# A change to a kernel

A Trainium2 kernel in Tile. Each change is traced through the code before it is run; then its result is given, and at the end why.

## The inputs

From the reference program:

~~~python
kernel_name = 'mk_conv_preact_d2_conv_nhwc96_29db72'
~~~

The reference program's inputs, by name, type and shape:

~~~text
x: float32 [1, 64, 64, 96]
L0_conv_in_proj_w: float32 [96, 384]
L0_conv_conv_w: float32 [192, 1, 3, 3]
L0_conv_conv_b: float32 [192]
L0_conv_x_proj_w: float32 [192, 38]
L0_conv_dt_proj_w: float32 [6, 192]
L0_conv_dt_proj_b: float32 [192]
L0_conv_A_log: float32 [192, 16]
L0_conv_D_skip: float32 [192]
L0_conv_out_proj_w: float32 [192, 96]
L0_conv_ln_g: float32 [192]
L0_conv_ln_b: float32 [192]
L1_conv_W_in: float32 [384, 96]
L1_conv_conv_w: float32 [192, 3]
L1_conv_conv_b: float32 [192]
L1_conv_W_x: float32 [38, 192]
L1_conv_W_dt: float32 [192, 6]
L1_conv_b_dt: float32 [192]
L1_conv_A_log: float32 [192, 16]
L1_conv_D: float32 [192]
L1_conv_W_out: float32 [96, 192]
~~~

## The kernel

This version passes the check below. Parts that the changes do not touch are left out, as marked.

~~~python
from contextlib import ExitStack
import numpy as np
import concourse.bass as bass
import concourse.tile as tile
from concourse import mybir
from concourse._compat import with_exitstack
from concourse.masks import make_identity
F32 = mybir.dt.float32
AF = mybir.ActivationFunctionType
ALU = mybir.AluOpType
PSUM = bass.MemoryType.PSUM
DRAM = bass.MemoryType.DRAM
H = W = 64
L = H * W
C = 96
DI = 192
NS = 16
R = 6
E = R + 2 * NS
P = 128
HALF = DI - P
GRP = 3
NB = 512
NCH = L // NB
CH = 1024
NSC = L // CH
GN_EPS = 1e-5
LN_EPS = 1e-5
UNITS = ([(n,) for n in range(NS)], [(n, n + NS // 2) for n in range(NS // 2)])
A_COL = (0, NS)
CB, DTB, DSK, LNG, LNB, ALOG = 0, 2, 4, 6, 8, 10
NVEC = ALOG + NS + NS // 2
def _log1p_coefficients(degree=9):
    cheb, poly = np.polynomial.chebyshev, np.polynomial.polynomial
    nodes = np.cos((np.arange(degree + 1) + 0.5) * np.pi / (degree + 1))
    at = (nodes + 1) / 2
    in_x = cheb.cheb2poly(cheb.chebfit(nodes, np.log1p(at) / at, degree))
    out = np.zeros(1)
    for a in in_x[::-1]:
        out = poly.polyadd(poly.polymul(out, [-1.0, 2.0]), [a])
    return [float(a) for a in out]
LOG1P = _log1p_coefficients()
WCLASS = ((0, 1, 160), (1, 2, 80), (2, 4, 56), (4, 16, 32))
DIRS = 4
WT = 192
WIN = WCLASS[0][2]
GONE = -105.0
def _log1p_quadratics(degree=8):
    cheb, poly = np.polynomial.chebyshev, np.polynomial.polynomial
    nodes = np.cos((np.arange(degree + 1) + 0.5) * np.pi / (degree + 1))
    at = (nodes + 1) / 2
    in_x = cheb.cheb2poly(cheb.chebfit(nodes, np.log1p(at) / at, degree))
    p = np.zeros(1)
    for a in in_x[::-1]:
        p = poly.polyadd(poly.polymul(p, [-1.0, 2.0]), [a])
    roots = [z for z in poly.polyroots(p) if z.imag > 0]
    assert len(roots) == degree // 2
    return float(p[-1]), [(-float(z.real), float(z.imag) ** 2) for z in roots]
LOG1P_S, LOG1P_Q = _log1p_quadratics()
def free(ap, *dims, at=0):
    return bass.AP(ap.tensor, ap.offset + at, [list(ap.ap[0]), *(list(d) for d in dims)])
def window_classes(t):
    found, at = [], 0
    for lo, hi, steps in WCLASS:
        hi = min(hi, NS // (1 + t))
        found.append((lo, hi - lo, steps, at))
        at += (hi - lo) * DIRS * steps
    return found, at
def reverse(ap):
    part, (step, n) = ap.ap
    return bass.AP(ap.tensor, ap.offset + (n - 1) * step, [list(part), [-step, n]])
def group_norm_scale(nc, sb, ps, grp, stats, name):
    mv = sb.tile([C, 2], F32, name=f"mv_{name}")
    nc.vector.bn_aggr(mv, stats)
    mean, dev, rstd = (sb.tile([C, 1], F32, name=f"{x}_{name}") for x in ("mean", "dev", "rstd"))
    p0 = ps.tile([C, 1], F32, tag="gn", name=f"gn0_{name}")
    nc.tensor.matmul(p0, grp, mv[:, 0:1], start=True, stop=True)
    nc.vector.tensor_scalar(mean, p0, 1.0 / GRP, None, ALU.mult)
    nc.vector.tensor_sub(dev, mv[:, 0:1], mean)
    nc.vector.scalar_tensor_tensor(dev, dev, dev, mv[:, 1:2], ALU.mult, ALU.add)
    p1 = ps.tile([C, 1], F32, tag="gn", name=f"gn1_{name}")
    nc.tensor.matmul(p1, grp, dev, start=True, stop=True)
    nc.vector.tensor_scalar(rstd, p1, 1.0 / GRP, GN_EPS, ALU.mult, ALU.add)
    nc.scalar.activation(rstd, rstd, AF.Sqrt)
    nc.vector.reciprocal(rstd, rstd)
    return mean, rstd
def load_layer(nc, sb, vec, w_z, w_x, dt_w, w_out, name):
    lay = {}
    lay["vec"] = sb.tile([P, NVEC], F32, name=f"vec_{name}")
    nc.sync.dma_start(lay["vec"], vec)
    lay["A"] = sb.tile([P, NVEC - ALOG], F32, name=f"A_{name}")
    nc.scalar.activation(lay["A"], lay["vec"][:, ALOG:], AF.Exp)
    nc.vector.tensor_scalar(lay["A"], lay["A"], -1.0, None, ALU.mult)
    lay["w_z"] = sb.tile([C, 2, P], F32, name=f"wz_{name}")
    nc.scalar.dma_start(lay["w_z"], w_z)
    lay["dt_w"] = sb.tile([R, 2, P], F32, name=f"dtw_{name}")
    nc.scalar.dma_start(lay["dt_w"], dt_w)
    for key, src, n in (("w_x", w_x, E), ("w_out", w_out, C)):
        lay[key] = [
            sb.tile([P, n], F32, name=f"{key}0_{name}"),
            sb.tile([HALF, n], F32, name=f"{key}1_{name}"),
        ]
        nc.sync.dma_start(lay[key][0], src[0:P])
        nc.sync.dma_start(lay[key][1], src[P:DI])
    return lay
def over_inner(nc, out, w, rhs0, rhs1):
    nc.tensor.matmul(out, w[0], rhs0, start=True, stop=False)
    nc.tensor.matmul(out, w[1], rhs1, start=False, stop=True)
def conv_in(nc, lay, u, sb, ps, w_in, conv_w, taps, shifted, dbl, name):
    wi = sb.tile([C, 2 * P], F32, name=f"wi_{name}")
    nc.sync.dma_start(wi, w_in)
    cw = sb.tile([C, taps, 2 * P], F32, name=f"cw_{name}")
    nc.scalar.dma_start(
        cw.rearrange("p k d -> p (k d)"),
        conv_w.rearrange("o k d -> o (k d)").to_broadcast([C, taps * 2 * P]),
    )
    for k in range(taps):
        nc.vector.tensor_mul(cw[:, k, :], cw[:, k, :], wi)
    for c in range(NCH):
        col = bass.ts(c, NB)
        for t in range(2):
            pc = ps.tile([P, NB], F32, tag="conv", bufs=3, name=f"pc_{name}_{c}_{t}")
            for k in range(taps):
                nc.tensor.matmul(
                    pc, cw[:, k, t * P : (t + 1) * P], shifted(c, k),
                    start=(k == 0), stop=(k == taps - 1),
                )
            nc.scalar.activation(
                u[:, t, col], pc, AF.Silu, bias=lay["vec"][:, CB + t : CB + t + 1]
            )
        pd = ps.tile([E, NB], F32, tag="dbl", bufs=2, name=f"pd_{name}_{c}")
        over_inner(nc, pd, lay["w_x"], u[:, 0, col], u[0:HALF, 1, col])
        nc.vector.tensor_copy(dbl[:, col], pd)
def make_dt(nc, tc, lay, t, dt, dbl_dram, name):
    bias = lay["vec"][:, DTB + t : DTB + t + 1]
    with tc.tile_pool(name=f"dt_{name}", bufs=2) as sb, tc.tile_pool(
        name=f"dtp_{name}", bufs=2, space=PSUM
    ) as ps:
        for c in range(NCH):
            col = bass.ts(c, NB)
            low = sb.tile([R, NB], F32, tag="low", name=f"low_{name}_{c}")
            nc.sync.dma_start(low, dbl_dram[0:R, col])
            pv = ps.tile([P, NB], F32, tag="pv", name=f"pv_{name}_{c}")
            nc.tensor.matmul(pv, lay["dt_w"][:, t, :], low, start=True, stop=True)
            e = sb.tile([P, NB], F32, tag="e", name=f"e_{name}_{c}")
            nc.scalar.activation(e, pv, AF.Abs, bias=bias)
            nc.scalar.activation(e, e, AF.Exp, scale=-1.0)
            nc.vector.tensor_scalar(dt[:, col], pv, bias, 0.0, ALU.add, ALU.max)
            p = sb.tile([P, NB], F32, tag="p", name=f"p_{name}_{c}")
            nc.vector.tensor_scalar(p, e, LOG1P[-1], None, ALU.mult)
            for a in LOG1P[-2::-1]:
                nc.vector.scalar_tensor_tensor(p, p, a, e, ALU.add, ALU.mult)
            nc.vector.tensor_add(dt[:, col], dt[:, col], p)
def load_states(nc, out, dbl_dram, first, states, c):
    share = P // len(states)
    for i, n in enumerate(states):
        row = dbl_dram[first + n : first + n + 1, bass.ts(c, CH)]
        nc.sync.dma_start(out[i * share : (i + 1) * share, :], row.to_broadcast([share, CH]))
def scan_tile(nc, lay, t, dt, w, gates, dbl_dram, fold, gate_bias, y, pools, name):
    units = UNITS[t]
    for ui, states in enumerate(units):
        a = lay["A"][:, A_COL[t] + ui : A_COL[t] + ui + 1]
        tag = f"{name}_{ui}"
        b, cc, da = [], [], []
        for c in range(NSC):
            b.append(pools["B"].tile([P, CH], F32, tag="B", name=f"B_{tag}_{c}"))
            load_states(nc, b[c], dbl_dram, R, states, c)
            cc.append(pools["C"].tile([P, CH], F32, tag="C", name=f"C_{tag}_{c}"))
            load_states(nc, cc[c], dbl_dram, R + NS, states, c)
            da.append(pools["dA"].tile([P, CH], F32, tag="dA", name=f"dA_{tag}_{c}"))
            nc.scalar.activation(da[c], dt[:, bass.ts(c, CH)], AF.Exp, scale=a)
        for gi, (backward, cum) in enumerate(gates):
            start = ui == 0 and gi == 0
            stop = ui == len(units) - 1 and gi == len(gates) - 1
            carry = 0.0
            for c in range(NSC)[:: -1 if backward else 1]:
                col = bass.ts(c, CH)
                if gi == 0:
                    nc.vector.tensor_mul(b[c], b[c], w[:, col])
                if cum is None:
                    f, into = b[c], b[c]
                else:
                    into = pools["g"].tile([P, CH], F32, tag="g", name=f"g_{tag}_{gi}_{c}")
                    nc.scalar.activation(into, cum[:, col], AF.Sigmoid, scale=a, bias=gate_bias)
                    nc.vector.tensor_mul(into, into, b[c])
                    f = into
                h = pools["h"].tile([P, CH], F32, tag="h", name=f"h_{tag}_{gi}_{c}")
                if backward:
                    nc.vector.tensor_tensor_scan(
                        reverse(h), reverse(da[c]), reverse(f), carry, ALU.mult, ALU.add
                    )
                    carry = h[:, 0:1]
                else:
                    nc.vector.tensor_tensor_scan(h, da[c], f, carry, ALU.mult, ALU.add)
                    carry = h[:, CH - 1 : CH]
                nc.vector.tensor_mul(into, h, cc[c])
                for k in range(CH // NB):
                    nc.tensor.matmul(
                        y[:, c * CH + k * NB : c * CH + (k + 1) * NB],
                        fold[t], into[:, bass.ts(k, NB)], start=start, stop=stop,
                    )
def layer0_front(nc, tc, out, keep, k, x, xT_dram, name):
    pad = out.tile([C, H + 2, W + 2], F32, name=f"pad{name}")
    nc.gpsimd.memset(pad, 0.0)
    norm = keep.tile([C, 2], F32, name=f"norm0{name}")
    with tc.tile_pool(name=f"front{name}", bufs=1) as sb, tc.tile_pool(
        name=f"frontp{name}", bufs=1, space=PSUM
    ) as ps:
        xt = sb.tile([P, L // P, C], F32, name=f"xt{name}")
# ... lines 210 to 216 left out
        xT = sb.tile([C, L], F32, name=f"xT{name}")
        stats = sb.tile([C, NCH, nc.vector.BN_STATS_DIM], F32, name=f"stats0{name}")
        for c in range(NCH):
            pt = ps.tile([C, NB], F32, tag="tr", bufs=2, name=f"pt{name}_{c}")
            for j in range(NB // P):
                nc.tensor.transpose(pt[:, bass.ts(j, P)], xt[:, c * (NB // P) + j, :], k["ident"])
# ... lines 223 to 226 left out
        rows = NB // W
# ... lines 228 to 236 left out
def tap_weights(nc, sb, w_in, conv_w, taps, name):
    wi = sb.tile([C, 2 * P], F32, name=f"wi_{name}")
    nc.sync.dma_start(wi, w_in)
    cw = sb.tile([C, taps, 2 * P], F32, name=f"cw_{name}")
    nc.scalar.dma_start(
        cw.rearrange("p k d -> p (k d)"),
        conv_w.rearrange("o k d -> o (k d)").to_broadcast([C, taps * 2 * P]),
    )
    for j in range(taps):
        nc.vector.tensor_mul(cw[:, j, :], cw[:, j, :], wi)
    return cw
def softplus(nc, sb, dt, pv, bias, k, shape, name):
    e, acc, q = (sb.tile([P, *shape], F32, tag=f"sp{n}", name=f"sp{n}_{name}") for n in "eaq")
    nc.scalar.activation(e, pv, AF.Abs, bias=bias)
    nc.scalar.activation(e, e, AF.Exp, scale=-1.0)
    nc.scalar.activation(dt, pv, AF.Relu, bias=bias)
    of = e
    for i, (_, b) in enumerate(LOG1P_Q):
        if i:
            q = sb.tile([P, *shape], F32, tag="spq", name=f"spq_{name}_{i}")
        nc.scalar.activation(q, e, AF.Square, bias=k["quad"][:, i : i + 1])
        nc.vector.scalar_tensor_tensor(acc, q, b, of, ALU.add, ALU.mult)
        of = acc
    nc.vector.scalar_tensor_tensor(dt, acc, LOG1P_S, dt, ALU.mult, ALU.add)
def windows(nc, tc, k, lay, uw, keep, dram, flag):
    dblw_dram = dram.tile([E, DIRS, WT], F32, name="dblw_dram")
    classes = [window_classes(t) for t in range(2)]
    n_col = classes[0][1]
    rows_dram = dram.tile([2, 2, n_col], F32, name="rows_dram")
    with tc.tile_pool(name="win", bufs=1) as sb, tc.tile_pool(
        name="winp", bufs=1, space=PSUM
    ) as ps:
        dblw = sb.tile([E, DIRS, WT], F32, name="dblw")
        for h in range(2):
            pd = ps.tile([E, 2, WT], F32, tag="wp", bufs=2, name=f"pdw_{h}")
# ... lines 272 to 289 left out
        for t in range(2):
            found, n_col = classes[t]
            flat = {}
            for part, key in enumerate("BC"):
                flat[key] = sb.tile([P, n_col], F32, name=f"w{key}_{t}")
# ... lines 295 to 300 left out
            dt = sb.tile([P, DIRS, WIN], F32, name=f"wdt_{t}")
            bias = lay["vec"][:, DTB + t : DTB + t + 1]
            for h in range(2):
                two = slice(2 * h, 2 * h + 2)
                pv = ps.tile([P, 2, WIN], F32, tag="wp", bufs=2, name=f"pvw_{t}_{h}")
# ... lines 306 to 309 left out
            w = sb.tile([P, DIRS, WIN], F32, name=f"ww_{t}")
            nc.vector.tensor_mul(w, dt, uw[:, t, :, 0:WIN])
            cum = sb.tile([P, DIRS, WIN], F32, name=f"wcum_{t}")
# ... lines 313 to 316 left out
            da, g = (sb.tile([P, n_col], F32, tag=f"w{n}", name=f"w{n}_{t}") for n in ("da", "g"))
            ends = sb.tile([P, NS // (1 + t), DIRS], F32, name=f"ends_{t}")
# ... lines 319 to 344 left out
            nc.vector.tensor_mul(g, g, flat["B"])
            h = flat["B"]
            nc.vector.tensor_tensor_scan(h, da, g, 0.0, ALU.mult, ALU.add)
            nc.vector.tensor_mul(g, h, flat["C"])
            y = keep.tile([P, DIRS, WT], F32, name=f"wy_{t}")
            nc.gpsimd.memset(y, 0.0)
            for ci, (first, n, steps, at) in enumerate(found):
# ... lines 352 to 355 left out
                total = sb.tile([P, DIRS, steps], F32, name=f"wsum_{t}_{ci}")
# ... lines 357 to 362 left out
            if t == 1:
                both = y
                y = keep.tile([P, DIRS, WT], F32, name="wy_both")
                for h in range(2):
                    py = ps.tile([P, 2, WT], F32, tag="wp", bufs=2, name=f"pyw_{h}")
# ... lines 368 to 372 left out
            worst = sb.tile([P, 1], F32, name=f"worst_{t}")
# ... lines 374 to 379 left out
        pf = ps.tile([1, P], F32, tag="wp", bufs=2, name="pflag")
        nc.tensor.transpose(pf, worst, k["ident"])
        most = sb.tile([1, 1], F32, name="most")
        nc.vector.tensor_reduce(most, pf, mybir.AxisListType.X, ALU.max)
        nc.vector.tensor_scalar(flag, most, GONE, None, ALU.is_gt)
    return ys
def add_windows(nc, v, ys):
    for t, y in enumerate(ys):
        at = t * L
# ... lines 389 to 398 left out
def layer0_short(nc, tc, k, lay, x, w_in, conv_w, v, xT_dram, dram, keep, flag):
    with tc.tile_pool(name="a", bufs=1) as sb, tc.tile_pool(name="ap", bufs=1, space=PSUM) as ps:
        pad, norm = layer0_front(nc, tc, sb, keep, k, x, xT_dram, "")
        cw = tap_weights(nc, sb, w_in, conv_w, 9, "0")
        uw = sb.tile([P, 2, DIRS, WT], F32, name="uw")
        rows, side = NB // W, WT // H
        for t in range(2):
            bias = lay["vec"][:, CB + t : CB + t + 1]
            pe = ps.tile([P, 2, H, side], F32, tag="conv", bufs=3, name=f"pe_{t}")
            for j in range(9):
                nc.tensor.matmul(
                    pe, cw[:, j, t * P : (t + 1) * P],
                    free(pad, (W - side, 2), (W + 2, H), (1, side), at=j // 3 * (W + 2) + j % 3),
                    start=(j == 0), stop=(j == 8),
                )
            for d in (2, 3):
                s = -1 if d == 3 else 1
                at = 2 * H * side - 1 if d == 3 else 0
                nc.scalar.activation(
                    uw[:, t, d, :].rearrange("p (w h) -> p w h", h=H),
                    free(pe, (s, side), (s * side, H), at=at), AF.Silu, bias=bias,
                )
        for c in (0, NCH - 1, *range(1, NCH - 1)):
            col = bass.ts(c, NB)
            for t in range(2):
                pc = ps.tile([P, NB], F32, tag="conv", bufs=3, name=f"pc_0_{c}_{t}")
                for j in range(9):
                    nc.tensor.matmul(
                        pc, cw[:, j, t * P : (t + 1) * P],
                        pad[:, c * rows + j // 3 : (c + 1) * rows + j // 3, j % 3 : j % 3 + W],
                        start=(j == 0), stop=(j == 8),
                    )
                u = sb.tile([P, NB], F32, tag="u", bufs=3, name=f"u_0_{c}_{t}")
                nc.scalar.activation(u, pc, AF.Silu, bias=lay["vec"][:, CB + t : CB + t + 1])
                if c == 0:
                    nc.gpsimd.tensor_copy(uw[:, t, 0, :], u[:, 0:WT])
                if c == NCH - 1:
                    nc.gpsimd.tensor_copy(uw[:, t, 1, :], reverse(u[:, NB - WT : NB]))
                nc.vector.tensor_scalar(v[:, t, col], u, k["d4"][:, t : t + 1], None, ALU.mult)
            if c == NCH - 1:
                ys = windows(nc, tc, k, lay, uw, sb, dram, flag)
        add_windows(nc, v, ys)
    return norm
def layer0_general(nc, tc, k, lay, x, w_in, conv_w, u, xT_dram, dram, keep):
    dbl_rows = dram.tile([E, L], F32, name="dbl_rows")
    dbl_cols = dram.tile([E, L], F32, name="dbl_cols")
    with tc.tile_pool(name="a", bufs=1) as sb, tc.tile_pool(name="ap", bufs=1, space=PSUM) as ps:
        pad, norm = layer0_front(nc, tc, sb, keep, k, x, xT_dram, "g")
        rows = NB // W
        dbl = sb.tile([E, L], F32, name="dbl0")
# ... lines 449 to 452 left out
        )
        nc.sync.dma_start(dbl_rows, dbl)
        dblc = sb.tile([E, L], F32, name="dblc")
        nc.vector.tensor_copy(
            dblc.rearrange("p (w h) -> p w h", h=H), dbl.rearrange("p (h w) -> p w h", w=W)
        )
        nc.scalar.dma_start(dbl_cols, dblc)
    for t in range(2):
        with tc.tile_pool(name=f"seq{t}", bufs=5) as seq:
            def seq_tile(name):
                return seq.tile([P, L], F32, tag="seq", name=f"{name}_{t}")
            def cumulate(dt, name):
                cf, cb = seq_tile(f"cf{name}"), seq_tile(f"cb{name}")
                one = k["ones"][:, 0:1].to_broadcast([P, L])
                nc.vector.tensor_tensor_scan(cf, one, dt, 0.0, ALU.mult, ALU.add)
                nc.vector.tensor_tensor_scan(
                    reverse(cb), one, reverse(dt), 0.0, ALU.mult, ALU.add
                )
                return [(False, cf), (True, cb)]
            dt = seq_tile("dt")
            make_dt(nc, tc, lay, t, dt, dbl_rows, f"g0_{t}")
            w = seq_tile("w")
            nc.vector.tensor_mul(w, dt, u[:, t, :])
            gates = cumulate(dt, "r")
            with ExitStack() as st:
                pools = {
                    k: st.enter_context(tc.tile_pool(name=f"{k}_{t}", bufs=n))
                    for k, n in (("B", 4), ("C", 4), ("dA", 4), ("g", 2), ("h", 2))
                }
                yp = st.enter_context(tc.tile_pool(name=f"y_{t}", bufs=1, space=PSUM))
                y = yp.tile([P, L], F32, tag="y", name=f"yr_{t}")
                scan_tile(nc, lay, t, dt, w, gates, dbl_rows, k["fold"], k["gate_bias"], y, pools, f"r{t}")
                dtc, wc = seq_tile("dtc"), seq_tile("wc")
                for to, of in ((dtc, dt), (wc, w)):
                    nc.scalar.copy(
                        to.rearrange("p (w h) -> p w h", h=H), of.rearrange("p (h w) -> p w h", w=W)
                    )
                for c in range(NCH):
                    col = bass.ts(c, NB)
                    nc.vector.scalar_tensor_tensor(
                        u[:, t, col], u[:, t, col], k["d4"][:, t : t + 1], y[:, col], ALU.mult, ALU.add
                    )
                gates = cumulate(dtc, "c")
                y = yp.tile([P, L], F32, tag="y", name=f"yc_{t}")
                scan_tile(nc, lay, t, dtc, wc, gates, dbl_cols, k["fold"], k["gate_bias"], y, pools, f"c{t}")
                for c in range(NCH):
                    nw = NB // H
                    view = u[:, t, :].rearrange("p (h w) -> p w h", w=W)[:, bass.ts(c, nw), :]
                    nc.vector.tensor_add(
                        view, view, y[:, bass.ts(c, NB)].rearrange("p (w h) -> p w h", h=H)
                    )
    return norm
def layer0_out(nc, tc, k, lay, u, mean0, rstd0, xT_dram, x1, stats):
    with tc.tile_pool(name="e", bufs=2) as sb, tc.tile_pool(name="ep", bufs=2, space=PSUM) as ps:
        gsc = [lay["vec"][:, LNG + t : LNG + t + 1] for t in range(2)]
        bsc = [lay["vec"][:, LNB + t : LNB + t + 1] for t in range(2)]
        mones = k["mones"]
        for c in range(NCH):
            col = bass.ts(c, NB)
            pm = ps.tile([P, NB], F32, tag="pm", name=f"pm_{c}")
            over_inner(nc, pm, mones, u[:, 0, col], u[0:HALF, 1, col])
            sq = sb.tile([P, 2, NB], F32, tag="sq", name=f"sq_{c}")
            for t in range(2):
                nc.vector.tensor_sub(u[:, t, col], u[:, t, col], pm)
                nc.scalar.activation(sq[:, t, :], u[:, t, col], AF.Square)
            pq = ps.tile([P, NB], F32, tag="pq", name=f"pq_{c}")
            over_inner(nc, pq, mones, sq[:, 0, :], sq[0:HALF, 1, :])
            sd = sb.tile([P, NB], F32, tag="sd", name=f"sd_{c}")
            nc.scalar.activation(sd, pq, AF.Sqrt, bias=k["ln_eps"])
            nc.vector.reciprocal(sd, sd)
            for t in range(2):
                nc.vector.scalar_tensor_tensor(
                    u[:, t, col], u[:, t, col], gsc[t], sd, ALU.mult, ALU.mult
                )
        for c in range(NCH):
            col = bass.ts(c, NB)
            xc = sb.tile([C, NB], F32, tag="xc", name=f"xc_{c}")
            nc.sync.dma_start(xc, xT_dram[:, col])
            xn = sb.tile([C, NB], F32, tag="xn", name=f"xn_{c}")
            nc.vector.tensor_scalar(xn, xc, mean0, rstd0, ALU.subtract, ALU.mult)
            for t in range(2):
                pz = ps.tile([P, NB], F32, tag="pz", name=f"pz0_{c}_{t}")
                nc.tensor.matmul(pz, lay["w_z"][:, t, :], xn, start=True, stop=True)
                sz = sb.tile([P, NB], F32, tag="sz", name=f"sz0_{c}_{t}")
                nc.scalar.activation(sz, pz, AF.Silu)
                nc.vector.scalar_tensor_tensor(
                    u[:, t, col], u[:, t, col], bsc[t], sz, ALU.add, ALU.mult
                )
            po = ps.tile([C, NB], F32, tag="po", name=f"po0_{c}")
            over_inner(nc, po, lay["w_out"], u[:, 0, col], u[0:HALF, 1, col])
            nc.vector.tensor_add(x1[:, col], po, xc)
            nc.vector.bn_stats(stats[:, c, :], x1[:, col])
def layer1(nc, tc, k, lay, w_in, conv_w, u, x1, pad1, stats, dbl_1, out):
    with tc.tile_pool(name="f", bufs=1) as sb, tc.tile_pool(name="fp", bufs=1, space=PSUM) as ps:
        mean1, rstd1 = group_norm_scale(nc, sb, ps, k["grp"], stats, "1")
        nc.gpsimd.memset(pad1[:, 0:2], 0.0)
        for c in range(NCH):
            nc.vector.tensor_scalar(
                pad1[:, 2 + c * NB : 2 + (c + 1) * NB], x1[:, bass.ts(c, NB)],
                mean1, rstd1, ALU.subtract, ALU.mult,
            )
        dbl = sb.tile([E, L], F32, name="dbl1")
        conv_in(
            nc, lay, u, sb, ps, w_in, conv_w, 3,
            lambda c, k: pad1[:, c * NB + k : (c + 1) * NB + k], dbl, "1",
        )
        nc.sync.dma_start(dbl_1, dbl)
    for t in range(2):
        with tc.tile_pool(name=f"seq1{t}", bufs=1) as seq:
            dt = seq.tile([P, L], F32, name=f"dt1_{t}")
            make_dt(nc, tc, lay, t, dt, dbl_1, f"1_{t}")
            w = seq.tile([P, L], F32, name=f"w1_{t}")
            nc.vector.tensor_mul(w, dt, u[:, t, :])
            with ExitStack() as st:
                pools = {
                    k: st.enter_context(tc.tile_pool(name=f"{k}1_{t}", bufs=n))
                    for k, n in (("B", 6), ("C", 6), ("dA", 6), ("h", 3))
                }
                yp = st.enter_context(tc.tile_pool(name=f"y1_{t}", bufs=1, space=PSUM))
                y = yp.tile([P, L], F32, tag="y", name=f"y1_{t}")
                scan_tile(
                    nc, lay, t, dt, w, [(False, None)], dbl_1, k["fold"], None, y, pools, f"s{t}"
                )
                for c in range(NCH):
                    col = bass.ts(c, NB)
                    nc.vector.scalar_tensor_tensor(
                        u[:, t, col], u[:, t, col], lay["vec"][:, DSK + t : DSK + t + 1],
                        y[:, col], ALU.mult, ALU.add,
                    )
    with tc.tile_pool(name="g", bufs=2) as sb, tc.tile_pool(name="gp", bufs=2, space=PSUM) as ps:
        for c in range(NCH):
            col = bass.ts(c, NB)
            for t in range(2):
                pz = ps.tile([P, NB], F32, tag="pz", name=f"pz1_{c}_{t}")
                nc.tensor.matmul(
                    pz, lay["w_z"][:, t, :], pad1[:, 2 + c * NB : 2 + (c + 1) * NB],
                    start=True, stop=True,
                )
                sz = sb.tile([P, NB], F32, tag="sz", name=f"sz1_{c}_{t}")
                nc.scalar.activation(sz, pz, AF.Silu)
                nc.vector.tensor_mul(u[:, t, col], u[:, t, col], sz)
            po = ps.tile([P, NB // P, C], F32, tag="po", name=f"po1_{c}")
            for j in range(NB // P):
                tok = slice(c * NB + j * P, c * NB + (j + 1) * P)
                for i, (lhsT, rhs) in enumerate((
                    (u[:, 0, tok], lay["w_out"][0]),
                    (u[0:HALF, 1, tok], lay["w_out"][1]),
                    (x1[:, tok], k["ident"][0:C, 0:C]),
                )):
                    nc.tensor.matmul(po[:, j, :], lhsT, rhs, start=(i == 0), stop=(i == 2))
            ob = sb.tile([P, NB // P, C], F32, tag="ob", name=f"ob_{c}")
            nc.scalar.copy(ob, po)
            nc.sync.dma_start(out[col].rearrange("(k p) d -> p k d", p=P), ob)
@with_exitstack
def tile_kernel(
    ctx: ExitStack, tc: tile.TileContext, x, w_in0, w_z0, cw0, w_x0, dt_w0, w_out0, vec0,
    w_in1, w_z1, cw1, w_x1, dt_w1, w_out1, vec1, out,
):
    nc = tc.nc
    const = ctx.enter_context(tc.tile_pool(name="const", bufs=1))
    dram = ctx.enter_context(tc.tile_pool(name="dram", bufs=1, space=DRAM))
    k = {}
    k["ident"] = ident = const.tile([P, P], F32, name="ident")
    make_identity(nc, ident)
    both = const.tile([P, P], F32, name="both")
    nc.vector.tensor_copy(both, ident)
    nc.vector.tensor_add(both[:, 0:HALF], both[:, 0:HALF], ident[:, HALF:P])
    nc.vector.tensor_copy(both[:, HALF:P], both[:, 0:HALF])
    k["fold"] = (ident, both)
    k["grp"] = grp = const.tile([C, C], F32, name="grp")
    nc.gpsimd.memset(grp, 1.0)
    for sign, base in ((1, 0), (-1, GRP - 1)):
        nc.gpsimd.affine_select(
            out=grp, in_=grp, compare_op=ALU.is_ge, fill=0.0, base=base,
            pattern=[[-GRP * sign, C // GRP], [0, GRP]], channel_multiplier=sign,
        )
    k["ones"] = const.tile([P, P], F32, name="ones")
    nc.gpsimd.memset(k["ones"], 1.0)
    mones = const.tile([P, P], F32, name="mones")
    nc.gpsimd.memset(mones, 1.0 / DI)
    k["mones"] = (mones, mones[0:HALF, :])
    k["gate_bias"] = const.tile([P, 1], F32, name="gate_bias")
    nc.gpsimd.memset(k["gate_bias"], -float(np.log(np.float64(np.float32(1e-12)))))
    k["ln_eps"] = const.tile([P, 1], F32, name="ln_eps")
    nc.gpsimd.memset(k["ln_eps"], LN_EPS)
    k["quad"] = const.tile([P, len(LOG1P_Q)], F32, name="quad")
    for i, (a, _) in enumerate(LOG1P_Q):
        nc.gpsimd.memset(k["quad"][:, i : i + 1], a)
    k["within"] = const.tile([P, DIRS, WIN], F32, name="within")
    nc.gpsimd.memset(k["within"], 1.0)
    nc.gpsimd.memset(k["within"][:, :, 0:1], 0.0)
    lay0 = load_layer(nc, const, vec0, w_z0, w_x0, dt_w0, w_out0, "0")
    lay1 = load_layer(nc, const, vec1, w_z1, w_x1, dt_w1, w_out1, "1")
    k["d4"] = const.tile([P, 2], F32, name="d4")
    nc.vector.tensor_scalar(k["d4"], lay0["vec"][:, DSK : DSK + 2], 4.0, None, ALU.mult)
    xT_dram = dram.tile([C, L], F32, name="xT_dram")
    dbl_1 = dram.tile([E, L], F32, name="dbl_1")
    flag = const.tile([1, 1], mybir.dt.int32, name="flag")
    flag_dram = dram.tile([1, 1], mybir.dt.int32, name="flag_dram")
    def run(general):
        g = "g" if general else ""
        with tc.tile_pool(name=f"res{g}", bufs=1) as res:
            u = res.tile([P, 2, L], F32, name=f"u{g}")
            if general:
                norm = layer0_general(
                    nc, tc, k, lay0, x, w_in0, cw0, u, xT_dram, dram, res
                )
            else:
                norm = layer0_short(
                    nc, tc, k, lay0, x, w_in0, cw0, u, xT_dram, dram, res, flag
                )
                nc.sync.dma_start(flag_dram, flag)
            with tc.tile_pool(name=f"one{g}", bufs=1) as one:
                x1 = one.tile([C, L], F32, name=f"x1{g}")
                pad1 = one.tile([C, L + 2], F32, name=f"pad1{g}")
                stats = one.tile([C, NCH, nc.vector.BN_STATS_DIM], F32, name=f"stats1{g}")
                layer0_out(nc, tc, k, lay0, u, *norm, xT_dram, x1, stats)
                layer1(nc, tc, k, lay1, w_in1, cw1, u, x1, pad1, stats, dbl_1, out)
    run(False)
    open_gates = nc.values_load(flag_dram, min_val=0, max_val=1)
    with tc.If(open_gates > 0):
        run(True)
def _tiles(a):
    return np.concatenate([a[..., :P], a[..., P:], a[..., P:]], axis=-1)
def _vectors(conv_b, dt_b, d, g, b, a_log):
    columns = [_tiles(v).reshape(2, P).T for v in (conv_b, dt_b, d, g, b)]
    low, high = a_log[P:, : NS // 2], a_log[P:, NS // 2 :]
    return np.concatenate([*columns, a_log[:P], np.concatenate([low, high])], axis=1)
def kernel(**inputs):
    import concourse.bacc as _bacc
    from concourse.bass_utils import run_bass_kernel_spmd as _run
    i = {k: np.asarray(v) for k, v in inputs.items()}
    l0 = {k[len("L0_conv_") :]: v for k, v in i.items() if k.startswith("L0_conv_")}
    l1 = {k[len("L1_conv_") :]: v for k, v in i.items() if k.startswith("L1_conv_")}
    w_in1 = l1["W_in"].T
    none = l1["D"]
    arrays = {
        "x": i["x"].reshape(L, C),
        "w_in0": _tiles(l0["in_proj_w"][:, :DI]),
        "w_z0": _tiles(l0["in_proj_w"][:, DI:]).reshape(C, 2, P),
        "cw0": _tiles(l0["conv_w"].reshape(DI, 9).T)[None],
        "w_x0": l0["x_proj_w"],
        "dt_w0": _tiles(l0["dt_proj_w"]).reshape(R, 2, P),
# ... lines 696 to 699 left out
        "w_in1": _tiles(w_in1[:, :DI]),
        "w_z1": _tiles(w_in1[:, DI:]).reshape(C, 2, P),
        "cw1": _tiles(l1["conv_w"].T)[None],
        "w_x1": l1["W_x"].T,
        "dt_w1": _tiles(l1["W_dt"].T).reshape(R, 2, P),
# ... lines 705 to 709 left out
    args = [
        nc.dram_tensor(f"in_{k}", v.shape, mybir.dt.from_np(v.dtype), kind="ExternalInput").ap()
        for k, v in arrays.items()
    ]
    args.append(nc.dram_tensor("out_0", (L, C), F32, kind="ExternalOutput").ap())
# ... lines 715 to 719 left out
~~~

## The check

Each version is built for the chip and then run in the instruction-level simulator with its race detector on. The run must end, and the outputs must be finite and agree with the reference within bounds. A version can fail by a data race, a semaphore race, a deadlock, NaN or inf, wrong values, a read of memory that it has not written, or a refusal by the build. The simulator fills memory that was never written with NaN and refuses most reads of bytes that still belong to an earlier tile. Tile gives a tile its slot at its first write; tiles of one tag take their slots in the order in which the code first writes them, while other ready work may be reordered; a deadlock over slots is found when the kernel is built.

## Change 1, to the kernel above

~~~diff
--- before.py
+++ after.py
@@ -6,6 +6,7 @@
 from concourse._compat import with_exitstack
 from concourse.masks import make_identity
 F32 = mybir.dt.float32
+BF16 = mybir.dt.bfloat16
 AF = mybir.ActivationFunctionType
 ALU = mybir.AluOpType
 PSUM = bass.MemoryType.PSUM
@@ -24,6 +25,9 @@
 NCH = L // NB
 CH = 1024
 NSC = L // CH
+CW = CH + NB
+B_ROWS, DT_ROW, C_ROW = 96, 96, 96 + R
+ROWS = C_ROW + NS
 GN_EPS = 1e-5
 LN_EPS = 1e-5
 UNITS = ([(n,) for n in range(NS)], [(n, n + NS // 2) for n in range(NS // 2)])
@@ -103,6 +107,36 @@
         nc.sync.dma_start(lay[key][0], src[0:P])
         nc.sync.dma_start(lay[key][1], src[P:DI])
     return lay
+def load_layer1(nc, sb, vec, w_z, w_x, dt_w, w_out):
+    lay = {}
+    lay["vec"] = sb.tile([P, NVEC], F32, name="vec_1")
+    nc.sync.dma_start(lay["vec"], vec)
+    lay["A"] = sb.tile([P, NVEC - ALOG], F32, name="A_1")
+    nc.scalar.activation(lay["A"], lay["vec"][:, ALOG:], AF.Exp)
+    nc.vector.tensor_scalar(lay["A"], lay["A"], -1.0, None, ALU.mult)
+    lay["w_z"] = sb.tile([C, 2, P], F32, name="wz_1")
+    nc.scalar.dma_start(lay["w_z"], w_z)
+    lay["dt_w"] = sb.tile([DT_ROW + R, 2, P], F32, name="dtw_1")
+    nc.scalar.dma_start(lay["dt_w"][DT_ROW:], dt_w)
+    lay["w_x"], lay["w_out"] = [], []
+    for t in range(2):
+        raw = sb.tile([P, E], F32, name=f"w_x_raw{t}")
+        w_o = sb.tile([P, C], F32, name=f"w_out{t}_1")
+        for to, src in ((raw, w_x), (w_o, w_out)):
+            if t == 0:
+                nc.sync.dma_start(to, src[0:P])
+            else:
+                nc.sync.dma_start(to[0:HALF], src[P:DI])
+                nc.sync.dma_start(to[HALF:P], src[P:DI])
+        wx = sb.tile([P, ROWS], F32, name=f"w_x{t}_1")
+        nc.gpsimd.memset(wx, 0.0)
+        for copy in range(3):
+            nc.gpsimd.tensor_copy(wx[:, 32 * copy : 32 * copy + NS], raw[:, R : R + NS])
+        nc.gpsimd.tensor_copy(wx[:, DT_ROW : DT_ROW + R], raw[:, 0:R])
+        nc.gpsimd.tensor_copy(wx[:, C_ROW : C_ROW + NS], raw[:, R + NS : E])
+        lay["w_x"].append(wx)
+        lay["w_out"].append(w_o)
+    return lay
 def over_inner(nc, out, w, rhs0, rhs1):
     nc.tensor.matmul(out, w[0], rhs0, start=True, stop=False)
     nc.tensor.matmul(out, w[1], rhs1, start=False, stop=True)
@@ -477,7 +511,7 @@
             with ExitStack() as st:
                 pools = {
                     k: st.enter_context(tc.tile_pool(name=f"{k}_{t}", bufs=n))
-                    for k, n in (("B", 4), ("C", 4), ("dA", 4), ("g", 2), ("h", 2))
+                    for k, n in (("B", 4), ("C", 4), ("dA", 4), ("g", 1), ("h", 2))
                 }
                 yp = st.enter_context(tc.tile_pool(name=f"y_{t}", bufs=1, space=PSUM))
                 y = yp.tile([P, L], F32, tag="y", name=f"yr_{t}")
@@ -542,67 +576,255 @@
             over_inner(nc, po, lay["w_out"], u[:, 0, col], u[0:HALF, 1, col])
             nc.vector.tensor_add(x1[:, col], po, xc)
             nc.vector.bn_stats(stats[:, c, :], x1[:, col])
-def layer1(nc, tc, k, lay, w_in, conv_w, u, x1, pad1, stats, dbl_1, out):
-    with tc.tile_pool(name="f", bufs=1) as sb, tc.tile_pool(name="fp", bufs=1, space=PSUM) as ps:
-        mean1, rstd1 = group_norm_scale(nc, sb, ps, k["grp"], stats, "1")
-        nc.gpsimd.memset(pad1[:, 0:2], 0.0)
-        for c in range(NCH):
+class Layer1:
+    def __init__(self, nc, tc, st, k, lay, w_in, conv_w, x1, stats, c_dram, out, g):
+        self.nc, self.k, self.lay, self.x1, self.c_dram, self.out = nc, k, lay, x1, c_dram, out
+        self.g = g
+        self.pools = {
+            n: st.enter_context(tc.tile_pool(name=f"{n}_1{g}", bufs=b))
+            for n, b in (
+                ("fix", 1), ("xn", 1), ("uz", 2), ("sp", 1), ("dt", 2), ("dup", 2), ("dbl", 1),
+                ("parts", 2), ("split", 1), ("C", 5), ("dA", 4), ("h", 4), ("v", 1), ("ob", 2),
+            )
+        }
+        fix = self.pools["fix"]
+        cw = tap_weights(nc, fix, w_in, conv_w, 3, f"1{g}")
+        self.cw = cw
+        with tc.tile_pool(name=f"gn1{g}", bufs=1, space=PSUM) as ps:
+            mean, self.rstd = group_norm_scale(nc, fix, ps, k["grp"], stats, f"1{g}")
+        self.shift = fix.tile([C, 1], F32, name=f"shift1{g}")
+        nc.vector.scalar_tensor_tensor(
+            self.shift, mean, -1.0, self.rstd, ALU.mult, ALU.mult
+        )
+        self.diag = fix.tile([P, 2, P], F32, name=f"diag{g}")
+        for t in range(2):
             nc.vector.tensor_scalar(
-                pad1[:, 2 + c * NB : 2 + (c + 1) * NB], x1[:, bass.ts(c, NB)],
-                mean1, rstd1, ALU.subtract, ALU.mult,
-            )
-        dbl = sb.tile([E, L], F32, name="dbl1")
-        conv_in(
-            nc, lay, u, sb, ps, w_in, conv_w, 3,
-            lambda c, k: pad1[:, c * NB + k : (c + 1) * NB + k], dbl, "1",
+                self.diag[:, t, :], k["ident"], lay["vec"][:, DSK + t : DSK + t + 1], None, ALU.mult
+            )
+        self.last = fix.tile([P, len(UNITS[0]) + len(UNITS[1])], F32, name=f"last{g}")
+        for n, b, width in (("f", 2, CH), ("y0", 1, CH), ("y1", 1, NB), ("misc", 1, NB)):
+            self.pools[n] = st.enter_context(
+                tc.tile_pool(name=f"{n}_1{g}", bufs=b, space=PSUM)
+            )
+    def tile(self, pool, shape, name, dtype=F32):
+        return self.pools[pool].tile(shape, dtype, tag=name, name=f"{name}{self.g}_{self.at}")
+    def misc(self, shape, name):
+        return self.pools["misc"].tile(shape, F32, tag="misc", name=f"{name}{self.g}_{self.at}")
+    def half1(self, hf):
+        return slice(hf * HALF, (hf + 1) * HALF)
+    def both_tiles(self, name, taps, evict):
+        nc = self.nc
+        for hf in range(2):
+            ps = self.misc([P, NB], f"{name}0{hf}")
+            for j, (w, xn) in enumerate(taps):
+                nc.tensor.matmul(
+                    ps, w[:, 0:P], xn[:, hf * NB : hf * NB + NB],
+                    start=(j == 0), stop=(j == len(taps) - 1),
+                )
+            evict(0, slice(hf * NB, hf * NB + NB), ps)
+            yield
+        ps = self.misc([P, NB], f"{name}1")
+        for j, (w, xn) in enumerate(taps):
+            for hf in range(2):
+                nc.tensor.matmul(
+                    ps[self.half1(hf), :], w[:, P : P + HALF], xn[:, hf * NB : hf * NB + NB],
+                    start=(j == 0), stop=(j == len(taps) - 1),
+                )
+        evict(1, slice(CH, CW), ps)
+        yield
+    def front(self, c, into):
+        nc, k, lay = self.nc, self.k, self.lay
+        self.at = at = c
+        xn = self.tile("xn", [C, CH + 2], "xn")
+        back = 2 if c else 0
+        if not c:
+            nc.gpsimd.memset(xn[:, 0:2], 0.0)
+        nc.scalar.activation(
+            xn[:, 2 - back :], self.x1[:, c * CH - back : (c + 1) * CH], AF.Identity,
+            scale=self.rstd, bias=self.shift,
         )
-        nc.sync.dma_start(dbl_1, dbl)
-    for t in range(2):
-        with tc.tile_pool(name=f"seq1{t}", bufs=1) as seq:
-            dt = seq.tile([P, L], F32, name=f"dt1_{t}")
-            make_dt(nc, tc, lay, t, dt, dbl_1, f"1_{t}")
-            w = seq.tile([P, L], F32, name=f"w1_{t}")
-            nc.vector.tensor_mul(w, dt, u[:, t, :])
-            with ExitStack() as st:
-                pools = {
-                    k: st.enter_context(tc.tile_pool(name=f"{k}1_{t}", bufs=n))
-                    for k, n in (("B", 6), ("C", 6), ("dA", 6), ("h", 3))
-                }
-                yp = st.enter_context(tc.tile_pool(name=f"y1_{t}", bufs=1, space=PSUM))
-                y = yp.tile([P, L], F32, tag="y", name=f"y1_{t}")
-                scan_tile(
-                    nc, lay, t, dt, w, [(False, None)], dbl_1, k["fold"], None, y, pools, f"s{t}"
-                )
-                for c in range(NCH):
-                    col = bass.ts(c, NB)
-                    nc.vector.scalar_tensor_tensor(
-                        u[:, t, col], u[:, t, col], lay["vec"][:, DSK + t : DSK + t + 1],
-                        y[:, col], ALU.mult, ALU.add,
-                    )
-    with tc.tile_pool(name="g", bufs=2) as sb, tc.tile_pool(name="gp", bufs=2, space=PSUM) as ps:
-        for c in range(NCH):
-            col = bass.ts(c, NB)
-            for t in range(2):
-                pz = ps.tile([P, NB], F32, tag="pz", name=f"pz1_{c}_{t}")
+        yield
+        uz = self.tile("uz", [P, 2, CW], "uz")
+        def with_bias(t, col, ps):
+            nc.scalar.activation(
+                uz[:, 0, col], ps, AF.Identity, bias=lay["vec"][:, CB + t : CB + t + 1]
+            )
+        def plain(t, col, ps):
+            nc.scalar.copy(uz[:, 1, col], ps)
+        self.at = at
+        yield from self.both_tiles(
+            "pc", [(self.cw[:, j, :], xn[:, j : j + CH]) for j in range(3)], with_bias
+        )
+        w_z = lay["w_z"].rearrange("c t p -> c (t p)")
+        self.at = at
+        yield from self.both_tiles("pz", [(w_z, xn[:, 2 : 2 + CH])], plain)
+        for i in range(2):
+            nc.scalar.activation(uz[:, i, :], uz[:, i, :], AF.Silu)
+        into["sz"] = uz[:, 1, :]
+        into["u"] = u = uz[:, 0, :]
+        yield
+        self.at = at
+        dbl = self.tile("dbl", [ROWS, CH], "dbl")
+        for hf in range(2):
+            self.at = at
+            ps = self.misc([ROWS, NB], f"pd{hf}")
+            half = self.half1(hf)
+            nc.tensor.matmul(
+                ps, lay["w_x"][0], u[:, hf * NB : hf * NB + NB], start=True, stop=False
+            )
+            nc.tensor.matmul(ps, lay["w_x"][1][half, :], u[half, CH:CW], start=False, stop=True)
+            nc.scalar.copy(dbl[:, hf * NB : hf * NB + NB], ps)
+            yield
+        nc.sync.dma_start(self.c_dram[:, bass.ts(c, CH)], dbl[C_ROW : C_ROW + NS, :])
+        self.at = at
+        e, dt = self.tile("sp", [P, CW], "e"), self.tile("dt", [P, CW], "dt")
+        def v_parts(t, col, ps):
+            bias = lay["vec"][:, DTB + t : DTB + t + 1]
+            nc.scalar.activation(e[:, col], ps, AF.Abs, bias=bias)
+            nc.scalar.activation(dt[:, col], ps, AF.Relu, bias=bias)
+        dt_rows = slice(DT_ROW, DT_ROW + R)
+        yield from self.both_tiles(
+            "pv", [(lay["dt_w"][dt_rows].rearrange("r t p -> r (t p)"), dbl[dt_rows, :])], v_parts
+        )
+        self.at = at
+        nc.scalar.activation(e, e, AF.Exp, scale=-1.0)
+        acc, of = self.tile("sp", [P, CW], "acc"), e
+        for i, (_, b) in enumerate(LOG1P_Q):
+            self.at = at
+            q = self.tile("sp", [P, CW], "q")
+            nc.scalar.activation(q, e, AF.Square, bias=k["quad"][:, i : i + 1])
+            nc.vector.scalar_tensor_tensor(acc, q, b, of, ALU.add, ALU.mult)
+            of = acc
+            if i % 2:
+                yield
+        nc.vector.scalar_tensor_tensor(dt, acc, LOG1P_S, dt, ALU.mult, ALU.add)
+        self.at = at
+        w = self.tile("dt", [P, CW], "w")
+        nc.gpsimd.tensor_mul(w, dt, u)
+        dt1, w1 = self.tile("dup", [P, CH], "dt1"), self.tile("dup", [P, CH], "w1")
+        for to, of in ((dt1, dt), (w1, w)):
+            for share in range(2):
+                for hf in range(2):
+                    nc.sync.dma_start(
+                        to[self.half1(share), hf * NB : hf * NB + NB], of[self.half1(hf), CH:CW]
+                    )
+        into["dt"], into["w"] = (dt[:, 0:CH], dt1), (w[:, 0:CH], w1)
+        yield
+        self.at = at
+        parts = self.tile("parts", [B_ROWS, CH], "parts", BF16)
+        rest = self.tile("split", [B_ROWS, CH], "rest")
+        mid = self.tile("split", [B_ROWS, CH], "mid", BF16)
+        nc.scalar.copy(parts, dbl[0:B_ROWS, :])
+        nc.gpsimd.tensor_sub(rest, dbl[0:B_ROWS, :], parts)
+        nc.scalar.copy(parts[32:64, :], rest[32:64, :])
+        nc.scalar.copy(mid[64:96, :], rest[64:96, :])
+        nc.gpsimd.tensor_sub(parts[64:96, :], rest[64:96, :], mid[64:96, :])
+        into["B"] = parts
+        yield
+    def unit(self, c, i, of):
+        nc, k, lay = self.nc, self.k, self.lay
+        self.at = f"{c}_{i}"
+        t = int(i >= NS)
+        ui = i - t * NS
+        a = lay["A"][:, A_COL[t] + ui : A_COL[t] + ui + 1]
+        cc = self.tile("C", [P, CH], "C")
+        load_states(nc, cc, self.c_dram, 0, UNITS[t][ui], c)
+        da = self.tile("dA", [P, CH], "dA")
+        nc.scalar.activation(da, of["dt"][t], AF.Exp, scale=a)
+        f = self.tile("f", [P, CH], "f")
+        for hf in range(2):
+            nc.tensor.matmul(
+                f[:, bass.ts(hf, NB)], k["pick"][:, i, :], of["B"][:, bass.ts(hf, NB)],
+                start=True, stop=True,
+            )
+        nc.vector.tensor_mul(f, f, of["w"][t])
+        h = self.tile("h", [P, CH], "h")
+        nc.vector.tensor_tensor_scan(
+            h, da, f, self.last[:, i : i + 1] if c else 0.0, ALU.mult, ALU.add
+        )
+        if c < NSC - 1:
+            nc.scalar.copy(self.last[:, i : i + 1], h[:, CH - 1 : CH])
+        nc.gpsimd.tensor_mul(cc, cc, h)
+        if t == 0:
+            if ui == 0:
+                of["y0"] = y = self.tile("y0", [P, CH], "y0")
+                for hf in range(2):
+                    nc.tensor.matmul(
+                        y[:, bass.ts(hf, NB)], self.diag[:, 0, :], of["u"][:, bass.ts(hf, NB)],
+                        start=True, stop=False,
+                    )
+            for hf in range(2):
                 nc.tensor.matmul(
-                    pz, lay["w_z"][:, t, :], pad1[:, 2 + c * NB : 2 + (c + 1) * NB],
-                    start=True, stop=True,
-                )
-                sz = sb.tile([P, NB], F32, tag="sz", name=f"sz1_{c}_{t}")
-                nc.scalar.activation(sz, pz, AF.Silu)
-                nc.vector.tensor_mul(u[:, t, col], u[:, t, col], sz)
-            po = ps.tile([P, NB // P, C], F32, tag="po", name=f"po1_{c}")
+                    of["y0"][:, bass.ts(hf, NB)], k["fold"][0], cc[:, bass.ts(hf, NB)],
+                    start=False, stop=(ui == NS - 1),
+                )
+        else:
+            if ui == 0:
+                of["y1"] = y = self.tile("y1", [P, NB], "y1")
+                nc.tensor.matmul(
+                    y, self.diag[:, 1, :], of["u"][:, CH:CW], start=True, stop=False
+                )
+            for hf in range(2):
+                nc.tensor.matmul(
+                    of["y1"][self.half1(hf), :], k["fold"][1][:, 0:HALF], cc[:, bass.ts(hf, NB)],
+                    start=False, stop=(ui == NS // 2 - 1),
+                )
+    def back(self, c, of):
+        nc, k, lay = self.nc, self.k, self.lay
+        self.at = c
+        v = of["v"]
+        nc.vector.tensor_mul(v[:, CH:CW], of["y1"], of["sz"][:, CH:CW])
+        yield
+        for hf in range(2):
+            self.at = c
+            po = self.misc([P, NB // P, C], f"po{hf}")
+            half = self.half1(hf)
             for j in range(NB // P):
-                tok = slice(c * NB + j * P, c * NB + (j + 1) * P)
                 for i, (lhsT, rhs) in enumerate((
-                    (u[:, 0, tok], lay["w_out"][0]),
-                    (u[0:HALF, 1, tok], lay["w_out"][1]),
-                    (x1[:, tok], k["ident"][0:C, 0:C]),
+                    (v[:, hf * NB + j * P : hf * NB + (j + 1) * P], lay["w_out"][0]),
+                    (v[half, CH + j * P : CH + (j + 1) * P], lay["w_out"][1][half, :]),
+                    (
+                        self.x1[:, c * CH + hf * NB + j * P : c * CH + hf * NB + (j + 1) * P],
+                        k["ident"][0:C, 0:C],
+                    ),
                 )):
                     nc.tensor.matmul(po[:, j, :], lhsT, rhs, start=(i == 0), stop=(i == 2))
-            ob = sb.tile([P, NB // P, C], F32, tag="ob", name=f"ob_{c}")
+            ob = self.tile("ob", [P, NB // P, C], "ob")
             nc.scalar.copy(ob, po)
-            nc.sync.dma_start(out[col].rearrange("(k p) d -> p k d", p=P), ob)
+            nc.sync.dma_start(
+                self.out[c * CH + hf * NB : c * CH + (hf + 1) * NB].rearrange(
+                    "(k p) d -> p k d", p=P
+                ),
+                ob,
+            )
+            yield
+    def gate0(self, c, of):
+        self.at = c
+        of["v"] = self.tile("v", [P, CW], "v")
+        self.nc.vector.tensor_mul(of["v"][:, 0:CH], of["y0"], of["sz"][:, 0:CH])
+    def run(self):
+        n_unit = len(UNITS[0]) + len(UNITS[1])
+        chunks = [{} for _ in range(NSC)]
+        for _ in self.front(0, chunks[0]):
+            pass
+        for c in range(NSC):
+            later = [self.back(c - 1, chunks[c - 1])] if c else []
+            if c + 1 < NSC:
+                later.append(self.front(c + 1, chunks[c + 1]))
+            work = (None for gen in later for _ in gen)
+            for i in range(n_unit):
+                self.unit(c, i, chunks[c])
+                if i == NS:
+                    self.gate0(c, chunks[c])
+                if i >= 1:
+                    next(work, None)
+            for _ in work:
+                pass
+        for _ in self.back(NSC - 1, chunks[-1]):
+            pass
+def layer1(nc, tc, k, lay, w_in, conv_w, x1, stats, c_dram, out, g):
+    with ExitStack() as st:
+        Layer1(nc, tc, st, k, lay, w_in, conv_w, x1, stats, c_dram, out, g).run()
 @with_exitstack
 def tile_kernel(
     ctx: ExitStack, tc: tile.TileContext, x, w_in0, w_z0, cw0, w_x0, dt_w0, w_out0, vec0,
@@ -638,36 +860,48 @@
     k["quad"] = const.tile([P, len(LOG1P_Q)], F32, name="quad")
     for i, (a, _) in enumerate(LOG1P_Q):
         nc.gpsimd.memset(k["quad"][:, i : i + 1], a)
+    k["pick"] = pick = const.tile([B_ROWS, NS + NS // 2, P], BF16, name="pick")
+    for r in range(0, B_ROWS, 32):
+        rows = slice(r, r + 32)
+        for first, n, at, cols in (
+            (0, NS, 0, slice(0, P)),
+            (0, NS // 2, NS, slice(0, HALF)),
+            (NS // 2, NS // 2, NS, slice(HALF, P)),
+        ):
+            width = cols.stop - cols.start
+            nc.gpsimd.tensor_copy(
+                pick[rows, at : at + n, cols],
+                free(ident[rows, :], (1, n), (0, width), at=r + first),
+            )
     k["within"] = const.tile([P, DIRS, WIN], F32, name="within")
     nc.gpsimd.memset(k["within"], 1.0)
     nc.gpsimd.memset(k["within"][:, :, 0:1], 0.0)
     lay0 = load_layer(nc, const, vec0, w_z0, w_x0, dt_w0, w_out0, "0")
-    lay1 = load_layer(nc, const, vec1, w_z1, w_x1, dt_w1, w_out1, "1")
+    lay1 = load_layer1(nc, const, vec1, w_z1, w_x1, dt_w1, w_out1)
     k["d4"] = const.tile([P, 2], F32, name="d4")
     nc.vector.tensor_scalar(k["d4"], lay0["vec"][:, DSK : DSK + 2], 4.0, None, ALU.mult)
     xT_dram = dram.tile([C, L], F32, name="xT_dram")
-    dbl_1 = dram.tile([E, L], F32, name="dbl_1")
+    c_dram = dram.tile([NS, L], F32, name="c_dram")
     flag = const.tile([1, 1], mybir.dt.int32, name="flag")
     flag_dram = dram.tile([1, 1], mybir.dt.int32, name="flag_dram")
     def run(general):
         g = "g" if general else ""
-        with tc.tile_pool(name=f"res{g}", bufs=1) as res:
-            u = res.tile([P, 2, L], F32, name=f"u{g}")
-            if general:
-                norm = layer0_general(
-                    nc, tc, k, lay0, x, w_in0, cw0, u, xT_dram, dram, res
-                )
-            else:
-                norm = layer0_short(
-                    nc, tc, k, lay0, x, w_in0, cw0, u, xT_dram, dram, res, flag
-                )
-                nc.sync.dma_start(flag_dram, flag)
-            with tc.tile_pool(name=f"one{g}", bufs=1) as one:
-                x1 = one.tile([C, L], F32, name=f"x1{g}")
-                pad1 = one.tile([C, L + 2], F32, name=f"pad1{g}")
-                stats = one.tile([C, NCH, nc.vector.BN_STATS_DIM], F32, name=f"stats1{g}")
+        with tc.tile_pool(name=f"one{g}", bufs=1) as one:
+            x1 = one.tile([C, L], F32, name=f"x1{g}")
+            stats = one.tile([C, NCH, nc.vector.BN_STATS_DIM], F32, name=f"stats1{g}")
+            with tc.tile_pool(name=f"res{g}", bufs=1) as res:
+                u = res.tile([P, 2, L], F32, name=f"u{g}")
+                if general:
+                    norm = layer0_general(
+                        nc, tc, k, lay0, x, w_in0, cw0, u, xT_dram, dram, res
+                    )
+                else:
+                    norm = layer0_short(
+                        nc, tc, k, lay0, x, w_in0, cw0, u, xT_dram, dram, res, flag
+                    )
+                    nc.sync.dma_start(flag_dram, flag)
                 layer0_out(nc, tc, k, lay0, u, *norm, xT_dram, x1, stats)
-                layer1(nc, tc, k, lay1, w_in1, cw1, u, x1, pad1, stats, dbl_1, out)
+            layer1(nc, tc, k, lay1, w_in1, cw1, x1, stats, c_dram, out, g)
     run(False)
     open_gates = nc.values_load(flag_dram, min_val=0, max_val=1)
     with tc.If(open_gates > 0):
~~~

### Trace

1. The hunks, in order.
- Constants: `BF16`, `CW` = 1536, `DT_ROW` = 96, `C_ROW` = 102, `ROWS` = 118.
- `load_layer1` adds `w_x` tiles with three copies of the B columns, and `dt_w` on rows 96 to 101.
- The general path's `g` pool goes from 2 buffers to 1.
- `Layer1` streams four chunks: SBUF tags `xn`, `uz`, `e`, `acc`, `q`, `dt`, `w`, `dt1`, `w1`, `dbl`, `parts`, `rest`, `mid`, `C`, `dA`, `h`, `v`, `ob`; PSUM tags `f`, `y0`, `y1`, `misc`.
- `pick` is a bf16 constant. `c_dram` replaces `dbl_1`. Pool `one` now encloses `res`.

2. PSUM in layer 1. `f` is 2 x 4096 B, so 4 banks; `y0` takes 2, `y1` 1, `misc` 1, for 8 in all. The `gn1` pool is closed before these open. Each matmul writes at most 512 fp32 columns, so the space fits exactly.

3. Do the new weights select the right rows? Unit 0 has `pick[p,0,:]` = `ident[p, r+0]`, so rows 0, 32 and 64 are one. Unit 16 has columns 0:64 from state 0 and 64:128 from state 8. Unit 23 takes states 7 and 15, matching `UNITS[1][7]`. Rows 16 to 31 of each block come from the zeroed columns of `wx`, so they hold finite zeros.

4. Do the three bf16 parts restore B? Rows 0:32 hold hi. Rows 32:64 become bf16 of `rest`. Rows 64:96 become `rest - mid`. The sum is hi + mid + lo. `mid[64:96]` is written before its read and other rows of `mid` are never read. GpSimd touches SBUF only here.

5. Operand rules. The dt matmul has both operands starting at partition 96 with K = 6. The second `pd` matmul for `hf` = 1 has both at 64 with K = 64, and `po` likewise. Those starts are among 0/32/64/96, as the Trainium skill's TensorE page requires. Output halves start at partitions 0 and 64. `tensor_mul(f, f, w)`, the scan and both gates have one PSUM input each. `gpsimd.tensor_mul(cc, cc, h)` and `w` use SBUF only.

6. Could one start clear another group's bits? In `both_tiles` the halves of `ps` start separately, in quadrants 0-1 and 2-3. The Trainium skill's PSUM page clears by bank and written quadrant, so they stay independent. `y1` starts over all 128 partitions with `diag`, then both halves add with `start=False`. `y0` starts each of its two banks once. No later start falls in them before `gate0` or `back`.

7. Values over the chunks. Chunk 0 zeroes `xn[:,0:2]` and fills columns 2 to 1025. Chunk 1 reads `x1[:,1022:2048]`, 1026 columns; chunk 3 reads 3070 to 4095. `shift` is -mean x rstd, matching the old normalisation. `dt1[half(share), hf*512...]` comes from `dt[half(hf), 1024:1536]`, so both shares hold all 1024 tokens. `last[:, i]` is written after chunk 0's scan and read in chunk 1. For chunk 3 nothing is written.

8. Slots. `work` offers 16 front steps plus 3 back steps against 23 calls. `back(c-1)` comes first, so `v` and `y1` are read out before `gate0(c)` and unit 16. `uz` of c+1 replaces c-1 after that same `back`. `dt`, `w`, `dt1`, `w1` and `parts` have two slots for chunks c and c+1. `dbl` of c+1 follows the splits and store of c. `q` is consumed by its own multiply. The general path's single `g` tile is read by matmuls before the next is written, so no cycle appears.

9. Space in layer 1. `const` is about 19040 B and `one` 16576. `fix` 5376, `xn` 4128, `uz` 24576, `sp` 18432, `dt` 24576, `dup` 16384, `dbl` 4096, `parts` 4096, `split` 6144, `C` 20480, `dA` 16384, `h` 16384, `v` 6144, `ob` 3072 give 170272. Total 205888, against about 208 KiB. It fits.

10. Space in the general path: 19040 + 16576 + 32800 + `seq` 81920 + B, C, dA 49152 + `g` 4096 + `h` 8192 = 211776. It fits by about 1,100 B; with two `g` buffers it would not.

11. Space in the short path, now with `x1` alive. Base is 19040 + 16576 + 32800 = 68416. Pool `a` holds `pad` 17440, `wi` 1024, `cw` 9216, `uw` 6144, `u` 6144, three `wy` 9216, so 49184. Pool `win` holds `dblw` 3072, B and C 38912, da and g 23552, dt, w and cum 15360, sums up to 10496, ends 384, small 96, and softplus tiles 3840 if their shape is two directions. That is up to 95712, and the total is up to 213312 B with 32 B rounding, or up to 212968 B unrounded. This upper figure lies at about 208 KiB. The softplus call and parts of `windows` are left out, so the total is not formed exactly. The page states the usable size only as approximate, and the question stays open.

12. Does another engine's view of `c_dram` race? `dbl[102:118]` is stored per chunk before `load_states` reads that column range, and Tile tracks the DRAM tile. The `If` body reuses `c_dram` in the same tracked way.

13. Weighing. Data flow, PSUM bits, partition starts, slots and chunk edges all close. The one serious risk is a build refusal for SBUF in the short path's window stage, where the upper estimate lies at the limit and cannot be completed. The riskiest new access is the accumulation into halves of `y1`, closed by the full-width `self.diag[:, 1, :]` matmul with `start=True`. The forecast is a narrow pass, with refusal for space the main alternative.

Verdict before the run: it passes the check (chance of passing: 60 in 100).

### Result

The version passed the check. It also gave the right result on a Trainium2 chip.

## Why change 1 passed

A near version deadlocked:

~~~text
DeadlockException: Deadlock detected!
Tile C_r0_0_3_3644 (needed by I-3645, InstDMACopy from kernel.py::192) is waiting for a slot of tag 'C' of pool 'C_0' (bufs=3); all of that tag's slots are held by C_r0_0_0_3626, C_r0_0_1_3632, C_r0_0_2_3638.
Tile wc_0_5097 (needed by I-5099, InstTensorCopy from kernel.py::521) is waiting for a slot of tag 'seq' of pool 'seq0' (bufs=5); all of that tag's slots are held by cbr_0_3602, cfr_0_3601, dt_0_3430, dtc_0_5096, w_0_3599.
Tile g_r0_0_1_2_3692 (needed by I-3693, InstActivation from kernel.py::218) is waiting for a slot of tag 'g' of pool 'g_0' (bufs=2); all of that tag's slots are held by g_r0_0_0_3_3676, g_r0_0_1_3_3684.
[cut]
~~~

From that version to this one:

~~~diff
--- before.py
+++ after.py
@@ -512,5 +512,5 @@
                 pools = {
                     k: st.enter_context(tc.tile_pool(name=f"{k}_{t}", bufs=n))
-                    for k, n in (("B", 4), ("C", 3), ("dA", 4), ("g", 2), ("h", 2))
+                    for k, n in (("B", 4), ("C", 4), ("dA", 4), ("g", 1), ("h", 2))
                 }
                 yp = st.enter_context(tc.tile_pool(name=f"y_{t}", bufs=1, space=PSUM))
~~~

`scan_tile` fills `cc[0]` to `cc[3]` before its gate loops. In the general path the gates are forward, then backward, so `cc[0]` to `cc[2]` are still wanted by the backward pass after all forward reads. NSC = 4 tiles are therefore live together, and `("C", 4)` holds them.

The near version had `("C", 3)`. Its message shows `C_r0_0_3` waiting while chunks 0, 1 and 2 hold every slot. Both `g` slots are held by `g_r0_0_0_3` and `g_r0_0_1_3`, whose `nc.vector.tensor_mul(into, h, cc[c])` needs that missing `C` tile. `g_r0_0_1_2` therefore waits, and the backward reads that would free chunks 2, 1 and 0 never come.

With four `C` slots, `("g", 1)` is enough: each gate tile is filled, multiplied and read by its matmuls before the next is written, and only `h` carries state onward. By the trace's figures, four `C` with two `g` would need 215872 B against about 212992 B; that combination was not run.

The deciding rule comes from the code's order of loads and gates, and the message confirms it: slots of a tag must cover all tiles held at once.

The trace in hindsight. The forecast was right. Step 8 decided the slot question for `g`, but it never counted the four live `C` tiles, the condition the near version broke; step 10 only sized them. Step 8 is false in "`work` offers 16 front steps": `front` yields 1 + 3 + 3 + 1 + 2 + 3 + 2 + 1 + 1 = 17, so with 3 from `back` there are 20 against 23 calls, and the conclusion stands. The sums 205888, 211776 and 213312 recount correctly from their listed terms. Step 11 assumed the softplus shape behind left-out lines; the pass settles that the build found room there, though not the exact total.

To carry over. When a change trades buffers between pools to save space, count for each tag the tiles held at once, including those a later backward pass still reads, and give that tag at least that many slots.
